# A change to a kernel

A Trainium2 kernel in raw Bass. Each change is traced through the code before it is run; then its result is given, and at the end why.

## The inputs

The reference program's inputs, by name, type and shape:

~~~text
L0_attn_x: float32 [1, 8192, 512]
L0_attn_wq: float32 [512, 512]
L0_attn_bq: float32 [512]
L0_attn_wk: float32 [512, 512]
L0_attn_bk: float32 [512]
L0_attn_wv: float32 [512, 512]
L0_attn_bv: float32 [512]
L0_attn_wbeta: float32 [512, 16]
L0_attn_bbeta: float32 [16]
L0_attn_wo: float32 [512, 512]
L0_attn_bo: float32 [512]
L0_attn_w1: float32 [512, 2048]
L0_attn_b1: float32 [2048]
L0_attn_w2: float32 [2048, 512]
L0_attn_b2: float32 [512]
L0_attn_ln1_scale: float32 [512]
L0_attn_ln2_scale: float32 [512]
L0_ffn_Win: float32 [512, 64]
L0_ffn_bin_: float32 [64]
L0_ffn_W1: float32 [64, 16]
L0_ffn_b1: float32 [64, 16]
L0_ffn_W2: float32 [64, 16]
L0_ffn_b2: float32 [64]
L0_ffn_Wout: float32 [64, 512]
L0_ffn_bout: float32 [512]
~~~

## The kernel

This version passes the check below. Parts that the changes do not touch are left out, as marked.

~~~python
from contextlib import ExitStack
import concourse.bass as bass
import concourse.mybir as mybir
import numpy as np
F32 = mybir.dt.float32
F32R = mybir.dt.float32r
ALU = mybir.AluOpType
ACT = mybir.ActivationFunctionType
AX = mybir.AxisListType
P = 128
D = 512
NF = D // P
HEADS, HD = 16, 32
GROUPS = HEADS // 4
# ... lines 15 to 19 left out
CH = 32
NC = SUP // CH
NU = GROUPS * NC
TC = TOK // CH
TU = GROUPS * TC
K2, V2, Q2, P2, B2 = range(5)
# ... lines 26 to 40 left out
PROJ = [("b", 0)] + [(k, g4) for g4 in range(GROUPS) for k in ("v", "q", "k")]
# ... lines 42 to 45 left out
NG = 2 * GROUPS
def solver_slots(systems):
    slots = [[] for _ in range(2 * NC * systems)]
    turn = 1200
    for s in range(1, systems):
        steps = [("turn", n, turn) for n in range(GROUPS)]
# ... lines 52 to 54 left out
        steps += [("back", n, turn) for n in range(GROUPS)]
        begin, end = max(0, 2 * (NC * (s - 1) - 8)), 2 * (NC * s - 8)
        share = sum(w for _, _, w in steps) / (end - begin - 1)
        credit, at = 0, 0
        for half in range(begin, end):
            credit += share
            while at < len(steps) and (credit > 0 or half == end - 1):
                credit -= steps[at][2]
                slots[half].append((s - 1, *steps[at][:2]))
                at += 1
    return slots
def macaron(nc, a, consts, out, x1_d, z_d, heads_d, lt_d, xt_d):
    T = a["L0_attn_x"].shape[1]
    NT, NS = T // TOK, T // SUP
    CHUNKS = NS * NC
    NBLK = T // P
# ... lines 71 to 85 left out
    def heads(b):
        return b.rearrange("p h j -> p (h j)")
    with ExitStack() as top:
        def sems(names):
            return [top.enter_context(nc.semaphore(n)) for n in names.split()]
        def sbuf(stack, name, shape, dt=F32):
            return stack.enter_context(nc.sbuf_tensor(name, shape, dt))
        bank = [top.enter_context(nc.psum_tensor(f"bank{i}", [P, 512], F32)) for i in range(8)]
# ... lines 94 to 102 left out
        rs_x1 = sbuf(top, "rs_x1", [P, NBLK])
        nm_x1 = sbuf(top, "nm_x1", [P, NBLK])
# ... lines 105 to 113 left out
        with ExitStack() as st:
            kb2 = [sbuf(st, f"kb{i}", [P, TC, GROUPS, CH]) for i in range(2)]
            vb = sbuf(st, "vb", [P, TC, GROUPS, CH])
            qk = sbuf(st, "qk", [P, 2, TC, GROUPS, CH])
            pb = sbuf(st, "pb", [P, TC, GROUPS, CH])
            rawk = sbuf(st, "rawk", [P, TC, GROUPS, CH])
            kbuf = sbuf(st, "kbuf", [P, TC, GROUPS, CH])
            ltb = sbuf(st, "ltb", [P, TC, GROUPS, CH])
            sq = sbuf(st, "sq", [P, TC, CH])
            bs = sbuf(st, "bs", [P, TC, CH])
            bg1 = [sbuf(st, f"bg{i}", [P, TC, GROUPS]) for i in range(2)]
# ... lines 125 to 130 left out
            bias = {n: sbuf(st, f"b{n}", [P, GROUPS]) for n in KINDS}
# ... lines 132 to 159 left out
        def group_in(t):
            n, r = divmod(t - AT0, EACH0)
            return n if r == 0 and 0 <= n < GROUPS else None
# ... lines 163 to 176 left out
        def sp_project(e):
# ... lines 178 to 186 left out
            def slot(t, k):
                return heads_d[t * TC:(t + 1) * TC, :, k, :].rearrange("c p x -> p c x")
# ... lines 189 to 193 left out
            def store_q(t):
                e.wait_ge(a_ev, 13 * t + PROJ_AT["q", 3] + 1)
                e.dma_start(slot(t, Q2), chunked(qk[:, 0, :, :, :])).then_inc(d_q, 16)
# ... lines 197 to 199 left out
            def store_b(t):
                e.wait_ge(o_kb, 4 * t + 4)
                e.dma_start(slot(t, B2), chunked(kbuf[:, :, :, :])).then_inc(d_b, 16)
# ... lines 203 to 227 left out
            for h in range(4):
                e.dma_start(bbeta[32 * h:32 * h + GROUPS, :],
# ... lines 230 to 256 left out
        def pe_project(e):
# ... lines 258 to 261 left out
            def turn_x(t, f):
# ... lines 263 to 265 left out
                for b in range(NB):
                    m = e.transpose(bank[bk][:, b * P:(b + 1) * P], Y[t % 2][:, b, f * P:(f + 1) * P], ident)
                m.then_inc(p_xt, 1)
                released[bk] = a_xT, 4 * t + f + 1
            def turn_h(t, f):
# ... lines 271 to 273 left out
                for b in range(NB):
                    m = e.transpose(bank[bk][:, b * P:(b + 1) * P], Y[t % 2][:, b, f * P:(f + 1) * P], ident)
                m.then_inc(p_ht, 1)
                released[bk] = v_lo, 4 * t + f + 1
            def hidden(t):
                e.wait_ge(a_xT, 4 * t + 4)
                bank_free(WIN_BANK)
                for f in range(NF):
                    m = e.matmul(bank[WIN_BANK][:, :], win[:, f, :], xT1[:, f, :], start=f == 0, stop=f == NF - 1)
                m.then_inc(p_win, 1)
                released[WIN_BANK] = a_relu, 8 * t + 8
            def ffn_out(t):
                e.wait_ge(v_g, 8 * t + 8)
                for b in range(NB):
                    bk = 6 + b % 2
                    bank_free(bk)
                    e.matmul(bank[bk][:, :], g1[:, b * P:(b + 1) * P], wout[:, :],
                             start=True, stop=True).then_inc(p_wout, 1)
                    released[bk] = v_x1, 4 * t + b + 1
            def project(t, j):
# ... lines 294 to 298 left out
                elif t == 0 and g4 == 0:
                    e.wait_ge(v_wlo, 4 * KINDS.index(kind) + 4)
                for f in range(NF):
# ... lines 302 to 304 left out
                    m = product(e, bank[bk][:, :], (w[0][:, f, c], w[1][:, f, c]),
# ... lines 306 to 308 left out
            def gram(t, n):
# ... lines 310 to 314 left out
                for i in range(8):
                    for h in range(4):
                        r, c = slice(32 * h, 32 * h + 32), 8 * (n % 2) + i
                        m = e.matmul(bank[bk][r, i * WIDE:(i + 1) * WIDE].rearrange("p (s i) -> p s i", s=2),
# ... lines 319 to 332 left out
            for t in range(NT):
# ... lines 334 to 339 left out
                for g4 in range(1, GROUPS):
# ... lines 341 to 349 left out
                for what, n in TURNS:
                    if what == "g":
                        gram(t, n)
                    elif what == "h" and t + 1 < NT:
                        turn_h(t + 1, n)
                    elif what == "x" and t + 2 < NT:
# ... lines 356 to 358 left out
        def act_project(e):
# ... lines 360 to 373 left out
            def x_turned(t, f):
# ... lines 375 to 382 left out
                e.activation(xT1[:, f, :], bank[X_BANK[f]][:, :], ACT.Copy).then_inc(a_xT, 1)
            def h_turned(t, f):
# ... lines 385 to 390 left out
                e.activation(hT1[0][:, f, :], bank[H_BANK[f]][:, :], ACT.Copy,
                             scale=ln1[:, f:f + 1]).then_inc(a_hi, 1)
            def relus(t, *hs):
                for h in hs:
# ... lines 395 to 400 left out
                    e.activation(relu1[h % 2][:, :], bank[WIN_BANK][:, :], ACT.Relu, bias=b1t[:, h:h + 1],
                                 scale=w1t[:, h:h + 1]).then_inc(a_relu, 1)
            def evict(t, j):
# ... lines 404 to 407 left out
                if kind == "b":
                    if t:
                        proj_free(t, j)
                    e.activation(proj[slot][:, :], bank[bk][:, :], ACT.Sigmoid,
                                 bias=bbeta[:, 0:1]).then_inc(a_ev, 1)
                elif kind == "v":
                    proj_free(t, j)
                    e.activation(proj[slot][:, :], bank[bk][:, :], ACT.Identity,
                                 bias=bias[kind][:, g4:g4 + 1]).then_inc(a_ev, 1)
                elif kind == "q":
# ... lines 418 to 420 left out
                    e.activation(qk[:, 0, :, g4, :], blocks(bank[bk][:, :]), ACT.Identity,
                                 bias=bias[kind][:, g4:g4 + 1]).then_inc(a_ev, 1)
                else:
                    if t:
                        e.wait_ge(p_gram, NG * (t - 1) + 2 * g4 + 2)
                    elif g4 == 0:
                        e.wait_ge(v_wb, 1)
                    e.activation(rawk[:, :, g4, :], blocks(bank[bk][:, :]), ACT.Identity,
                                 bias=bias[kind][:, g4:g4 + 1]).then_inc(a_ev, 1)
            def proj_free(t, j):
# ... lines 431 to 436 left out
                elif m >= 0:
# ... lines 438 to 444 left out
            def split(i):
                e.wait_ge(d_stage[i % 8], 16 * (i // 8 + 1))
                e.activation(pieces1[i][1], stage1[i % 8], ACT.Copy).then_inc(a_whi, 1)
# ... lines 448 to 459 left out
            e.activation(wout[:, :], wout[:, :], ACT.Copy, scale=0.5).then_inc(a_half, 1)
            e.activation(boutb[:, :], boutb[:, :], ACT.Copy, scale=0.5).then_inc(a_half, 1)
# ... lines 462 to 467 left out
            e.activation(wp["b"][0][:, :, :], wbeta, ACT.Copy).then_inc(a_wb, 1)
            split(0)
            relus(0, 4, 5)
            split(1)
            relus(0, 6, 7)
            for i in range(2, 7):
                split(i)
            norm1(0, 0)
            norm1(0, 1)
            split(7)
            norm1(0, 2)
            norm1(0, 3)
            split(8)
            for f in range(NF):
                h_turned(0, f)
            split(9)
            split(10)
            norm0(1, 0)
            split(11)
# ... lines 487 to 490 left out
            for t in range(NT):
# ... lines 492 to 531 left out
                for what, n in TURNS:
                    if what == "h" and t + 1 < NT:
                        h_turned(t + 1, n)
                    elif what == "x" and t + 2 < NT:
                        x_turned(t + 2, n)
            square(NT - 1, 3)
        def dve_project(e):
# ... lines 539 to 570 left out
            def add_ffn(t):
                for b in range(NB):
                    e.wait_ge(p_wout, 4 * t + b + 1)
                    e.wait_ge(v_xb, 4 * t + b + 1)
                    e.tensor_tensor(X[t % 2][:, b, :], bank[6 + b % 2][:, :], X[t % 2][:, b, :],
# ... lines 576 to 602 left out
            def h_low(t, f):
                e.wait_ge(a_hi, 4 * t + f + 1)
                e.scalar_tensor_tensor(hT1[1][:, f, :], bank[H_BANK[f]][:, :], ln1[:, f:f + 1], hT1[0][:, f, :],
# ... lines 606 to 626 left out
            def scale_k(t, g4):
# ... lines 628 to 634 left out
                e.tensor_tensor(K, K, nrm[:, u].unsqueeze(2).broadcast_to([P, TC, HD]), ALU.mult).then_inc(v_kn, 1)
# ... lines 636 to 642 left out
            def mask(t, n):
                g4, c = n // 2, slice(8 * (n % 2), 8 * (n % 2) + 8)
                gb = bank[6 + n % 2][:, :].rearrange("p (u s i) -> p u s i", s=2, i=CH)
# ... lines 646 to 665 left out
            def split(i):
                e.wait_ge(a_whi, i + 1)
                e.tensor_tensor(pieces1[i][2], stage1[i % 8], pieces1[i][1], ALU.subtract).then_inc(v_wlo, 1)
# ... lines 669 to 679 left out
            for h in range(4):
                e.tensor_copy(wbeta[:, :, 32 * h:32 * h + GROUPS], wbraw[:, :, h:HEADS:4]).then_inc(v_wbc, 1)
            e.wait_ge(a_wb, 1)
            e.tensor_tensor(wp["b"][1][:, :, :], wbeta, wp["b"][0][:, :, :], ALU.subtract).then_inc(v_wb, 1)
            split(0)
            sums(0, 4, 5)
            split(1)
            sums(0, 6, 7)
            split(2)
            add_ffn(0)
            split(3)
            stats_x1(0, 0)
            stats_x1(0, 1)
            split(4)
# ... lines 694 to 696 left out
            split(5)
            shift1(0)
            split(6)
            scale_h(0, 0)
            scale_h(0, 1)
            split(7)
            scale_h(0, 2)
            scale_h(0, 3)
            split(8)
# ... lines 706 to 709 left out
            split(9)
# ... lines 711 to 713 left out
            split(10)
            shift0(1)
            add_bout(1, 0)
            split(11)
            for b in range(1, NB):
                add_bout(1, b)
            for t in range(NT):
# ... lines 721 to 799 left out
                for what, n in TURNS:
                    if what == "g":
                        mask(t, n)
                    elif what == "h" and t + 1 < NT:
# ... lines 804 to 813 left out
        def pool_project(e):
# ... lines 815 to 829 left out
                e.tensor_tensor(ri[:, :], ri[:, :], neg_half, ALU.pow).then_inc(o_ri, 1)
            def betas(t):
                e.wait_ge(v_bs, t + 1)
                if t >= 2:
                    e.wait_ge(o_kb, 4 * (t - 1))
                e.tensor_copy(bg1[t % 2][:, :, :], bs[:, :, 0:GROUPS]).then_inc(o_bg, 1)
            def root(t, g4):
                e.wait_ge(v_nrm, 4 * t + g4 + 1)
                u = slice(g4 * TC, (g4 + 1) * TC)
                e.tensor_tensor(nrm[:, u], nrm[:, u], pos_half.broadcast_to([P, TC]), ALU.pow).then_inc(o_pow, 1)
            def beta_k(t, g4):
                e.wait_ge(v_kn, 4 * t + g4 + 1)
                e.wait_ge(o_bg, t + 1)
                if t:
                    e.wait_ge(d_b, 16 * t)
                    e.wait_ge(v_kbT, 4 * (t - 1) + g4 + 1)
                else:
                    e.wait_ge(v_wlo, 12)
                e.tensor_tensor(kbuf[:, :, g4, :], kb2[t % 2][:, :, g4, :],
                                bg1[t % 2][:, :, g4:g4 + 1].broadcast_to([P, TC, HD]), ALU.mult).then_inc(o_kb, 1)
            def solve0(n, k):
                j, base = k // 2 + 1, SOLVES0 * n
                rows = CH - 1 - j
                tt = tmp0[:, 0:rows * j].rearrange("p (i k) -> p i k", i=rows)
                if k == 0:
                    e.wait_ge(v_turn0, n + 1)
                    e.memset(diagonal0, 1.0)
                if k:
                    e.wait_ge(o_sol0, base + k)
                if k % 2 == 0:
                    e.tensor_tensor(tt, N0[:, j + 1:CH, j:j + 1].broadcast_to([P, rows, j]),
                                    N0[:, j:j + 1, 0:j].broadcast_to([P, rows, j]), ALU.mult).then_inc(o_sol0, 1)
                else:
                    e.tensor_tensor(N0[:, j + 1:CH, 0:j], N0[:, j + 1:CH, 0:j], tt, ALU.add).then_inc(o_sol0, 1)
            def system0(t, place):
                for n in range(GROUPS):
                    at = 4 * (t - AT0 - EACH0 * n) + place - 2
                    if 0 <= at < 10:
                        for k in range(6 * at, 6 * at + 6):
                            solve0(n, k)
            e.memset(b2t[:, :], 0.0).then_inc(o_zb2, 1)
            e.memset(wbeta, 0.0).then_inc(o_z, 1)
            e.memset(bbeta[:, :], 0.0).then_inc(o_z, 1)
            deviation0(0)
            deviation1(0)
            inverse(0)
            deviation0(1)
            for t in range(NT):
                betas(t)
                if t:
                    beta_k(t - 1, 2)
                    root(t - 1, 3)
                system0(t, 0)
                if t + 2 < NT:
                    deviation0(t + 2)
                if t:
                    beta_k(t - 1, 3)
                system0(t, 1)
                root(t, 0)
                beta_k(t, 0)
                if t + 1 < NT:
                    deviation1(t + 1)
                root(t, 1)
                if t + 1 < NT:
                    inverse(t + 1)
                beta_k(t, 1)
                system0(t, 2)
                root(t, 2)
                system0(t, 3)
            beta_k(NT - 1, 2)
            root(NT - 1, 3)
            beta_k(NT - 1, 3)
        with ExitStack() as st:
            wo = sbuf(st, "wo_hi", [P, NF, D], F32R), sbuf(st, "wo_lo", [P, NF, D], F32R)
            bo = sbuf(st, "bo", [P, D])
            ringA = sbuf(st, "ringA", [P, 4, 3, P])
            ringB = sbuf(st, "ringB", [P, 4, 3, P])
            lt = sbuf(st, "lt", [P, NC, GROUPS, CH])
            xt = [sbuf(st, f"xt{i}", [P, NC, GROUPS, CH]) for i in range(2)]
            sysf = sbuf(st, "sysf", [P, GROUPS, CH * (CH + 1)])
# ... lines 910 to 916 stand in the diff
        stage2 = [b[:, :] for b in x1b + zb]
        RK, RV, RX = range(3)
        RQ, RP, RB = range(3)
        sysb = sysf[:, :, 0:CH * CH].rearrange("p n (i j) -> p n i j", i=CH)
        diagonal = sysf[:, :, :].rearrange("p n (i x) -> p n i x", x=CH + 1)[:, :, :, 0]
        SLOTS = solver_slots(NS)
        SOLVES = 2 * (CH - 2)
        B_WO, B_R, B_DELTA, B_STATE, B_OUT = 0, (1, 3), (4, 5), 6, (7, 2)
        d_bo, d_lt = sems("d_bo d_lt")
        d_A, d_B = sems("d_A0 d_A1 d_A2 d_A3"), sems("d_B0 d_B1 d_B2 d_B3")
        d_x1b, d_z = sems("d_xb0 d_xb1"), sems("d_z0 d_z1")
        p_R, p_delta, p_state, p_o, p_wo = sems("p_R p_delta p_state p_o p_wo")
        a_wohi, a_delta, a_state, a_y2, a_ohi = sems("a_wohi a_delta a_state a_y2 a_ohi")
        v_turn, v_sol, v_back, v_olo, v_z = sems("v_turn v_sol v_back v_olo v_z")
        o_s0, o_sol, o_yb = sems("o_s0 o_sol o_yb")
        def pair_half(b, q):
            return b[:, :, q % 2 * 2 * CH:(q % 2 + 1) * 2 * CH]
        def pair_bank(q):
            return bank[B_OUT[q % 2]][:, 0:2 * P].rearrange("p (n t) -> p n t", n=GROUPS)
        def sp_delta(e):
            def load_system(s):
                if s >= 2:
                    e.wait_ge(v_turn, 4 * (s - 1))
                e.dma_start(lt[:, :, :, :], lt_d[s]).then_inc(d_lt, 16)
# ... lines 941 to 948 stand in the diff
                    e.wait_ge(v_back, 4 * s)
                e.dma_start(ringA[:, c % 4, RK:RV + 1, :], heads_d[chunk, :, K2:V2 + 1, :]).then_inc(d_A[c % 4], 16)
                if s:
                    e.dma_start(ringA[:, c % 4, RX, :],
                                xt[s % 2][:, chunk % NC, :, :].rearrange("p n i -> p (n i)")).then_inc(d_A[c % 4], 16)
                else:
                    e.dma_start(ringA[:, c % 4, RX, :],
# ... lines 956 to 963 stand in the diff
                    e.wait_ge(a_y2, blk - 1)
                elif blk == 0:
                    e.wait_ge(v_z, 16)
                e.dma_start(x1b[i][:, :], x1_d[blk * P:(blk + 1) * P, :]).then_inc(d_x1b[i], 16)
            def store_z(blk):
                e.wait_ge(v_z, 8 * blk + 24)
                e.dma_start(z_d[blk * P:(blk + 1) * P, :], zb[blk % 2][:, :]).then_inc(d_z[blk % 2], 16)
            for c in range(2):
                load_a(c)
            load_b(0)
            for c in range(2, 4):
                load_a(c)
            for c in range(1, 4):
                load_b(c)
            for k in range(NF):
                e.dma_start(stage2[k], a["L0_attn_wo"][k * P:(k + 1) * P, :]).then_inc(d_stage[k], 16)
            load_system(1)
            e.dma_start(bo[:, :], row(a["L0_attn_bo"], D)).then_inc(d_bo, 16)
            for c in range(4, 6):
                load_a(c)
            load_x1(0)
# ... lines 985 to 996 stand in the diff
                    store_z(blk - 2)
                if 1 <= blk and blk + 1 < NBLK:
# ... lines 999 to 1010 stand in the diff
            def tiles(out, lhsT, rhs, first):
                for n in range(GROUPS):
                    for h in range(4):
                        r = slice(32 * h, 32 * h + 32)
                        m = e.matmul(out[r, n, :], lhsT[r, n, :], rhs[r, n, :], start=first and n == 0, stop=True,
                                     skip_group_check=True)
                return m
            def split(b):
                return b.rearrange("p (n d) -> p n d", n=GROUPS)
            def place(j):
                return split(bank[B_DELTA[j // 2]][:, j % 2 * P:(j % 2 + 1) * P])
            def outputs(j):
                return pair_bank(j // 2)[:, :, j % 2 * CH:(j % 2 + 1) * CH]
            def values(j):
                tiles(place(j), split(ringA[:, j, RX, :]), split(ringA[:, j, RV, :]), j % 2 == 0)
            def keys(j):
                tiles(split(bank[B_R[j % 2]][:, 0:P]), split(ringA[:, j, RK, :]), split(ringA[:, j, RX, :]),
                      True).then_inc(p_R, 1)
            def ahead(j):
# ... lines 1030 to 1038 stand in the diff
                tiles(outputs(j), de[j % 2], split(ringB[:, j, RP, :]), False).then_inc(p_o, 1)
            def out_product(ks):
                for k in ks:
                    f, (x, y) = k // 3, ((0, 0), (0, 1), (1, 0))[k % 3]
                    m = e.matmul(bank[B_WO][:, :], oh[x][:, f, :], wo[y][:, f, :], start=k == 0, stop=k == 11)
                    if k == 11:
                        m.then_inc(p_wo, 1)
            e.wait_ge(done1, 5)
            e.wait_ge(o_s0, 1)
            e.matmul(bank[B_STATE][:, 0:P], heads(sT[0][:, :, :]), heads(sT[0][:, :, :]), start=True, stop=True)
# ... lines 1049 to 1061 stand in the diff
                        e.wait_ge(a_state, now)
# ... lines 1063 to 1106 stand in the diff
        def act_delta(e):
            def keys(c):
                e.wait_ge(p_R, c + 1)
                m = e.activation(heads(nR[c % 2][:, :, :]), bank[B_R[c % 2]][:, 0:P], ACT.Copy, scale=-1.0)
                if c == 0:
                    m.then_inc(a_state, 2)
            def delta(c):
                e.wait_ge(p_delta, c + 1)
                e.activation(heads(de[c % 2][:, :, :]), bank[B_DELTA[(c // 2) % 2]][:, c % 2 * P:(c % 2 + 1) * P],
# ... lines 1116 to 1124 stand in the diff
                i = blk % 2
                e.wait_ge(d_x1b[i], 16 * (blk // 2 + 1))
                if blk >= 2:
                    e.wait_ge(d_z[i], 16 * (blk // 2))
                e.activation(zb[i][:, :], x1b[i][:, :], ACT.Identity, bias=nm_x1[:, blk:blk + 1],
                             scale=rs_x1[:, blk:blk + 1]).then_inc(a_y2, 1)
            def split_wo(k):
# ... lines 1132 to 1154 stand in the diff
            def turn(s, n):
                if n == 0:
                    e.wait_ge(d_lt, 16 * (s + 1))
                if s:
                    e.wait_ge(v_back, 4 * (s - 1) + n + 1)
                e.transpose(sysb[:, n, :, :], lt[:, :, n, :].rearrange("p c i -> p i c")).then_inc(v_turn, 1)
            def back(s, n):
                e.wait_ge(v_sol, SOLVES * (s + 1))
                if n == 0:
                    e.wait_ge(o_sol, (SOLVES + 1) * (s + 1))
                    if s >= 2:
                        for j in range(4):
                            e.wait_ge(d_A[j], 32 * (NC // 4) * s)
                e.transpose(xt[(s + 1) % 2][:, :, n, :].rearrange("p c i -> p i c"), sysb[:, n, :, :]).then_inc(v_back, 1)
            def solve(s, kind, j):
                rows, n = CH - 1 - j, SOLVES * s + 2 * (j - 1)
                N = sysb[:, 0:3, :, :]
                tt = tmp[:, 0:3, 0:rows * j].rearrange("p n (i k) -> p n i k", i=rows)
                if kind == "mul":
                    if j == 1:
                        e.wait_ge(v_turn, 4 * s + 4)
                    else:
                        e.wait_ge(v_sol, n)
                    e.tensor_tensor(tt, N[:, :, j + 1:CH, j:j + 1].broadcast_to([P, 3, rows, j]),
                                    N[:, :, j:j + 1, 0:j].broadcast_to([P, 3, rows, j]), ALU.mult).then_inc(v_sol, 1)
                else:
                    e.wait_ge(v_sol, n + 1)
                    e.tensor_tensor(N[:, :, j + 1:CH, 0:j], N[:, :, j + 1:CH, 0:j], tt, ALU.add).then_inc(v_sol, 1)
            def solver(c, half):
                for s, kind, j in SLOTS[2 * c + half]:
                    if kind == "turn":
                        turn(s, j)
                    elif kind == "back":
                        back(s, j)
                    else:
                        solve(s, kind, j)
            def low(q):
                e.wait_ge(a_ohi, q + 1)
                e.tensor_tensor(pair_half(oh[1], q), pair_bank(q), pair_half(oh[0], q), ALU.subtract).then_inc(v_olo, 4)
            def add_out(blk):
                i = blk % 2
                e.wait_ge(p_wo, blk + 2)
                e.wait_ge(o_yb, blk + 1)
                e.tensor_tensor(zb[i][:, :], bank[B_WO][:, :], zb[i][:, :], ALU.add).then_inc(v_z, 8)
            e.wait_ge(done1, 5)
            e.memset(oh[0][:, :, :].bitcast(F32), 0.0)
            e.memset(oh[1][:, :, :].bitcast(F32), 0.0).then_inc(v_olo, 8)
            for k in range(NF):
                e.wait_ge(a_wohi, k + 1)
                m = e.tensor_tensor(wo[1][:, k, :], stage2[k], wo[0][:, k, :], ALU.subtract)
# ... lines 1205 to 1218 stand in the diff
            def solve(s, kind, j):
                rows, n = CH - 1 - j, (SOLVES + 1) * s + 2 * j - 1
                N = sysb[:, 3, :, :]
                tt = tmp[:, 3, 0:rows * j].rearrange("p (i k) -> p i k", i=rows)
                if kind == "mul":
                    if j == 1:
                        e.wait_ge(v_turn, 4 * s + 4)
                        e.memset(diagonal, 1.0).then_inc(o_sol, 1)
                    else:
                        e.wait_ge(o_sol, n)
                    e.tensor_tensor(tt, N[:, j + 1:CH, j:j + 1].broadcast_to([P, rows, j]),
                                    N[:, j:j + 1, 0:j].broadcast_to([P, rows, j]), ALU.mult).then_inc(o_sol, 1)
                else:
                    e.wait_ge(o_sol, n + 1)
                    e.tensor_tensor(N[:, j + 1:CH, 0:j], N[:, j + 1:CH, 0:j], tt, ALU.add).then_inc(o_sol, 1)
            def solver(c, half):
                for s, kind, j in SLOTS[2 * c + half]:
                    if kind in ("mul", "add"):
                        solve(s, kind, j)
            def add_bo(blk):
                i = blk % 2
                e.wait_ge(a_y2, blk + 1)
                if blk == 0:
# ... lines 1242 to 1247 stand in the diff
                if at == 1 and blk:
                    add_bo(blk - 1)
                solver(c, 0)
                solver(c, 1)
            add_bo(NBLK - 1)
        with ExitStack() as st:
            w1 = sbuf(st, "w1_hi", [P, NF, DFF], F32R), sbuf(st, "w1_lo", [P, NF, DFF], F32R)
            w2 = sbuf(st, "w2_hi", [P, NM, D], F32R), sbuf(st, "w2_lo", [P, NM, D], F32R)
            b1m = sbuf(st, "b1m", [P, NM])
            ln2 = sbuf(st, "ln2", [P, NF])
            b2b = sbuf(st, "b2b", [P, D])
            hT3 = sbuf(st, "h2_hi", [P, NF, TOK], F32R), sbuf(st, "h2_lo", [P, NF, TOK], F32R)
            xT3 = sbuf(st, "x2T", [P, NF, TOK])
            Z = [sbuf(st, f"Z{i}", [P, NB, D]) for i in range(2)]
            H = sbuf(st, "H", [P, NB, D])
            gl = [sbuf(st, f"gl{i}", [P, TOK]) for i in range(2)]
            gh = [(sbuf(st, f"gh{i}", [P, TOK], F32R), sbuf(st, f"glo{i}", [P, TOK], F32R)) for i in range(2)]
            g3 = sbuf(st, "g3", [P, TOK])
            stats3 = sbuf(st, "stats3", [P, NB, 6])
            mv3 = sbuf(st, "mv3", [P, NB, 2])
            rs3 = sbuf(st, "rs3", [P, NB])
            nm3 = sbuf(st, "nm3", [P, NB])
            ss3 = sbuf(st, "ss3", [P, NB])
            relu3 = [sbuf(st, f"relu3{i}", [P, TOK]) for i in range(2)]
        stage3 = [xT3[:, f, :] for f in range(NF)] + [Z[1][:, b, :] for b in range(NB)]
        pieces3 = []
        for n in range(4):
            c = slice(n * D, (n + 1) * D)
            pieces3 += [(a["L0_attn_w1"][k * P:(k + 1) * P, c], w1[0][:, k, c], w1[1][:, k, c]) for k in range(NF)]
            pieces3 += [(a["L0_attn_w2"][m * P:(m + 1) * P, :], w2[0][:, m, :], w2[1][:, m, :])
                        for m in range(4 * n, 4 * n + 4)]
        NP3 = len(pieces3)
        d_H, d_w3 = sems("d_H d_w3")
        SMALL3 = 16 * 3
        p_ht3, p_xt3, p_up, p_down = sems("p_ht3 p_xt3 p_up p_down")
        a_whi3, a_ss, a_hi3, a_xT3, a_gl, a_gh, a_y3, a_relu3 = sems(
            "a_whi3 a_ss a_hi3 a_xT3 a_gl a_gh a_y3 a_relu3")
        v_wlo3, v_ms, v_hs, v_lo3, v_gl, v_x2, v_bn3, v_ag3, v_nm3, v_g3, v_o = sems(
            "v_wlo3 v_ms v_hs v_lo3 v_gl v_x2 v_bn3 v_ag3 v_nm3 v_g3 v_o")
        o_ms, o_zx, o_sb, o_rs3, o_xb3 = sems("o_ms o_zx o_sb o_rs3 o_xb3")
        def sp_dense(e):
            def load_z(t):
                if t >= 2:
                    e.wait_ge(d_x1[t % 2], 16 * ((NT + t) // 2))
                if t == 1:
                    e.wait_ge(v_wlo3, NP3)
                e.dma_start(Z[t % 2][:, :, :], z_v[t]).then_inc(d_x[t % 2], 16)
            def load_x1(t):
                e.wait_ge(p_ht3, 4 * t + 4)
                if t:
                    e.wait_ge(p_xt3, 4 * t)
                e.dma_start(H[:, :, :], x1_v[t]).then_inc(d_H, 16)
            def store(t):
                e.wait_ge(v_o, 4 * t + 4)
                e.dma_start(out_v[t], Z[t % 2][:, :, :]).then_inc(d_x1[t % 2], 16)
            load_z(0)
            e.dma_start(b1m[:, :], a["L0_attn_b1"].rearrange("(g p) -> p g", p=P), **SHORT).then_inc(d_w3, 16)
            e.dma_start(ln2[:, :], a["L0_attn_ln2_scale"].rearrange("(g p) -> p g", p=P), **SHORT).then_inc(d_w3, 16)
            e.dma_start(b2b[:, :], row(a["L0_attn_b2"], D)).then_inc(d_w3, 16)
            for i in range(NP3):
                if i >= 8:
                    e.wait_ge(v_wlo3, i - 8 + 1)
                e.dma_start(stage3[i % 8], pieces3[i][0]).then_inc(d_stage[i % 8], 16)
            for t in range(NT):
                load_x1(t)
                if t:
                    store(t - 1)
                if t + 1 < NT:
                    load_z(t + 1)
            store(NT - 1)
            e.wait_ge(d_x1[0], 16 * NT)
            e.wait_ge(d_x1[1], 16 * NT)
        def pe_dense(e):
            released = {}
            def bank_free(bk):
                if bk in released:
                    e.wait_ge(*released[bk])
            def turn_h(t, f):
                bk = 6 + f % 2
                e.wait_ge(v_hs, 4 * t + 4)
                bank_free(bk)
                for b in range(NB):
                    m = e.transpose(bank[bk][:, b * P:(b + 1) * P], H[:, b, f * P:(f + 1) * P], ident)
                m.then_inc(p_ht3, 1)
                released[bk] = v_lo3, 4 * t + f + 1
            def turn_x(t, f):
# ... lines 1334 to 1336 left out
                for b in range(NB):
                    m = e.transpose(bank[bk][:, b * P:(b + 1) * P], H[:, b, f * P:(f + 1) * P], ident)
                m.then_inc(p_xt3, 1)
                released[bk] = a_xT3, 4 * t + f + 1
            def hidden(t):
                e.wait_ge(a_xT3, 4 * t + 4)
                bank_free(6)
                for f in range(NF):
                    m = e.matmul(bank[6][:, :], win[:, f, :], xT3[:, f, :], start=f == 0, stop=f == NF - 1)
                m.then_inc(p_win, 1)
                released[6] = a_relu3, 8 * t + 8
            def ffn_out(t, b):
# ... lines 1349 to 1352 left out
                e.matmul(bank[bk][:, :], g3[:, b * P:(b + 1) * P], wout[:, :],
                         start=True, stop=True).then_inc(p_wout, 1)
                released[bk] = v_o, 4 * t + b + 1
            def up(t, m):
# ... lines 1357 to 1359 left out
                for f in range(NF):
# ... lines 1361 to 1364 left out
                    r = product(e, bank[bk][:, :], (w1[0][:, f, c], w1[1][:, f, c]),
# ... lines 1366 to 1368 left out
            def down(t, m):
# ... lines 1370 to 1373 left out
                for b in range(NB):
                    if m == 0:
                        bank_free(2 + b)
                    r = product(e, bank[2 + b][:, :], [x[:, b * P:(b + 1) * P] for x in gh[k]],
# ... lines 1378 to 1381 left out
            def ffn(t, m):
# ... lines 1383 to 1385 left out
                elif m == 6:
                    hidden(t)
                elif m in (8, 9):
# ... lines 1389 to 1409 left out
        def act_dense(e):
# ... lines 1411 to 1419 left out
            def h_turned(t, f):
# ... lines 1421 to 1426 left out
                e.activation(hT3[0][:, f, :], bank[6 + f % 2][:, :], ACT.Copy, scale=ln2[:, f:f + 1]).then_inc(a_hi3, 1)
            def gelu(t, m):
# ... lines 1429 to 1432 left out
                e.activation(gl[k][:, :], bank[k][:, :], ACT.Gelu_apprx_tanh, bias=b1m[:, m:m + 1]).then_inc(a_gl, 1)
# ... lines 1434 to 1436 left out
                e.activation(gh[k][0][:, :], gl[k][:, :], ACT.Copy).then_inc(a_gh, 1)
# ... lines 1438 to 1445 left out
            def x_turned(t, f):
# ... lines 1447 to 1452 left out
                e.activation(xT3[:, f, :], bank[6 + f % 2][:, :], ACT.Copy).then_inc(a_xT3, 1)
            def relus(t, *hs):
                for h in hs:
# ... lines 1456 to 1459 left out
                    e.activation(relu3[h % 2][:, :], bank[6][:, :], ACT.Relu, bias=b1t[:, h:h + 1],
                                 scale=w1t[:, h:h + 1]).then_inc(a_relu3, 1)
            def split(i):
                e.wait_ge(d_stage[i % 8], STAGED3[i % 8] + 16 * (i // 8 + 1))
                e.activation(pieces3[i][1], stage3[i % 8], ACT.Copy).then_inc(a_whi3, 1)
            def ffn(t, m):
# ... lines 1466 to 1468 left out
                elif m == 3:
                    normalize(t, 2)
                    normalize(t, 3)
                elif m in (4, 5):
                    x_turned(t, 2 * (m - 4))
                    x_turned(t, 2 * (m - 4) + 1)
                elif m == 6:
                    relus(t, 0, 1, 2, 3)
                elif m == 7:
# ... lines 1478 to 1483 left out
            for i in range(NP3):
                split(i)
# ... lines 1486 to 1501 left out
        def dve_dense(e):
# ... lines 1503 to 1509 left out
            def h_low(t, f):
                e.wait_ge(a_hi3, 4 * t + f + 1)
                e.scalar_tensor_tensor(hT3[1][:, f, :], bank[6 + f % 2][:, :], ln2[:, f:f + 1], hT3[0][:, f, :],
# ... lines 1513 to 1519 left out
            def add_mlp(t):
                e.wait_ge(p_down, NM * t + NM)
                e.wait_ge(o_sb, 4 * t + 4)
                for b in range(NB):
                    e.tensor_tensor(Z[t % 2][:, b, :], bank[2 + b][:, :], Z[t % 2][:, b, :], ALU.add).then_inc(v_x2, 1)
# ... lines 1525 to 1549 left out
            def add_ffn(t, b):
                e.wait_ge(p_wout, 4 * (NT + t) + b + 1)
                e.wait_ge(o_xb3, 4 * t + b + 1)
                e.tensor_tensor(Z[t % 2][:, b, :], bank[6 + b % 2][:, :], Z[t % 2][:, b, :], ALU.add).then_inc(v_o, 1)
            def split(i):
                e.wait_ge(a_whi3, i + 1)
                e.tensor_tensor(pieces3[i][2], stage3[i % 8], pieces3[i][1], ALU.subtract).then_inc(v_wlo3, 1)
            def ffn(t, m):
# ... lines 1558 to 1560 left out
                elif m == 1:
# ... lines 1562 to 1564 left out
                elif m == 2:
                    shift(t)
                elif m == 6:
                    sums(t, 0, 1, 2, 3)
                elif m == 7:
                    sums(t, 4, 5, 6, 7)
                elif m in (8, 9):
# ... lines 1572 to 1578 left out
            for i in range(NP3):
                split(i)
# ... lines 1581 to 1638 left out
        def _(e):
            sp_project(e)
            e.wait_ge(done1, 4)
            e.wait_ge(d_xt0, 16 * GROUPS)
# ... lines 1643 to 1649 left out
            for s in d_z:
                e.wait_ge(s, 16 * (NBLK // 2))
# ... lines 1652 to 1685 left out
def kernel(**inputs):
# ... lines 1687 to 1700 left out
    T = shape[1]
# ... lines 1702 to 1704 left out
    heads_d = nc.dram_tensor("heads_scratch", (T // CH, P, 5, GROUPS * CH), f32).ap()
    lt_d = nc.dram_tensor("lt_scratch", (T // SUP, P, NC, GROUPS, CH), f32).ap()
    xt_d = nc.dram_tensor("xt_scratch", (NC, P, GROUPS, CH), f32).ap()
    macaron(nc, args, consts, out, x1_d, z_d, heads_d, lt_d, xt_d)
    r = _run(nc, [arrays], core_ids=[0])
    return r.results[0]["out"]
~~~

## The check

Each version is built for the chip and then run in the instruction-level simulator with its race detector on. The run must end, and the outputs must be finite and agree with the reference within bounds. A version can fail by a data race, a semaphore race, a deadlock, NaN or inf, wrong values, a read of memory that it has not written, or a refusal by the build. The simulator fills memory that was never written with NaN and refuses most reads of bytes that still belong to an earlier tile.

## Change 1, to the kernel above

~~~diff
--- before.py
+++ after.py
@@ -910,7 +910,7 @@
             tmp = sbuf(st, "tmp", [P, GROUPS, 16 * 15])
             nR = [sbuf(st, f"nR{i}", [P, GROUPS, CH]) for i in range(2)]
             de = [sbuf(st, f"de{i}", [P, GROUPS, HD]) for i in range(2)]
-            sT = [sbuf(st, f"sT{i}", [P, GROUPS, HD]) for i in range(2)]
+            sT = [sbuf(st, f"sT{i}", [P, GROUPS, HD]) for i in range(4)]
             oh = sbuf(st, "oT_hi", [P, GROUPS, P], F32R), sbuf(st, "oT_lo", [P, GROUPS, P], F32R)
             x1b = [sbuf(st, f"x1b{i}", [P, D]) for i in range(2)]
             zb = [sbuf(st, f"zb{i}", [P, D]) for i in range(2)]
@@ -941,8 +941,8 @@
             def load_a(c):
                 chunk = c if c < CHUNKS else c - 4
                 s = chunk // NC
-                if c > 4 and c % 4 == 0:
-                    e.wait_ge(p_o, c - 4)
+                if c >= 4 and c % 4 < 2:
+                    e.wait_ge(p_delta, max(1, c - 4))
                 elif c >= 4:
                     e.wait_ge(p_R, c - 3)
                 if s and c % NC == 0:
@@ -956,8 +956,8 @@
                                 xt_d[chunk].rearrange("p n i -> p (n i)")).then_inc(d_A[c % 4], 16)
             def load_b(c):
                 if c >= 4:
-                    e.wait_ge(p_o, c - 3)
-                e.dma_start(ringB[:, c % 4, :, :], heads_d[c, :, Q2:B2 + 1, :]).then_inc(d_B[c % 4], 16)
+                    e.wait_ge(p_o, c - 2)
+                e.dma_start(ringB[:, c % 4, :, :], heads_d[c if c < CHUNKS else c - 4, :, Q2:B2 + 1, :]).then_inc(d_B[c % 4], 16)
             def load_x1(blk):
                 i = blk % 2
                 if blk >= 2:
@@ -985,12 +985,14 @@
             load_x1(1)
             for blk in range(NBLK + 1):
                 c = 4 * blk
-                if c + 6 < CHUNKS + 2:
+                if c + 6 < CHUNKS + 4:
                     load_a(c + 6)
-                if c + 4 < CHUNKS:
+                if blk and c + 3 < CHUNKS:
+                    load_b(c + 3)
+                if c + 7 < CHUNKS + 4:
+                    load_a(c + 7)
+                if c + 4 <= CHUNKS:
                     load_b(c + 4)
-                if c + 7 < CHUNKS + 2:
-                    load_a(c + 7)
                 if c % NC == 12 and c // NC + 2 < NS:
                     load_system(c // NC + 2)
                 if blk >= 2:
@@ -999,12 +1001,11 @@
                     load_x1(blk + 1)
                 if c + 5 < CHUNKS:
                     load_b(c + 5)
+                if c + 8 < CHUNKS + 4:
+                    load_a(c + 8)
+                if c + 6 < CHUNKS:
                     load_b(c + 6)
-                if c + 8 < CHUNKS + 2:
-                    load_a(c + 8)
-                if c + 7 < CHUNKS:
-                    load_b(c + 7)
-                if c + 9 < CHUNKS + 2:
+                if c + 9 < CHUNKS + 4:
                     load_a(c + 9)
             store_z(NBLK - 1)
         def pe_delta(e):
@@ -1030,9 +1031,9 @@
                 values(j)
                 keys(j)
             def delta(j):
-                tiles(place(j), nR[j % 2], sT[j % 2], False).then_inc(p_delta, 1)
+                tiles(place(j), nR[j % 2], sT[j], False).then_inc(p_delta, 1)
             def out_state(j):
-                tiles(outputs(j), sT[j % 2], split(ringB[:, j, RQ, :]), j % 2 == 0)
+                tiles(outputs(j), sT[j], split(ringB[:, j, RQ, :]), j % 2 == 0)
             def state(j):
                 tiles(split(bank[B_STATE][:, 0:P]), split(ringB[:, j, RB, :]), de[j % 2], False).then_inc(p_state, 1)
             def out_delta(j):
@@ -1049,13 +1050,18 @@
             for j in range(2):
                 e.wait_ge(d_A[j], 32)
                 ahead(j)
+            e.wait_ge(d_A[2], 32)
+            e.wait_ge(d_A[3], 32)
+            e.wait_ge(d_B[0], 16)
+            e.wait_ge(d_B[3], 16)
             with e.register("now") as now, e.register("out") as out, e.register("slot_a") as slot_a, \
-                    e.register("next_a") as next_a, e.register("slot_b") as slot_b:
+                    e.register("next_a") as next_a, e.register("slot_b") as slot_b, e.register("next_b") as next_b:
                 e.reg_mov(now, 1)
                 e.reg_mov(out, 4)
-                e.reg_mov(slot_a, 32)
+                e.reg_mov(slot_a, 64)
                 e.reg_mov(next_a, 64)
                 e.reg_mov(slot_b, 16)
+                e.reg_mov(next_b, 32)
                 with nc.Fori(0, NBLK, 1, engines=bass.OrderedEngineSet([mybir.EngineType.PE]),
                              hint_back_edge=True, head_slot={mybir.EngineType.PE: 0}):
                     for j in range(4):
@@ -1063,44 +1069,51 @@
                         e.reg_add(now, now, 1)
                         delta(j)
                         if j == 0:
-                            e.wait_ge(d_B[0], slot_b)
+                            ahead(2)
+                        elif j == 1:
+                            ahead(3)
+                        elif j == 2:
+                            out_state(1)
+                            out_delta(1)
+                            e.wait_ge(d_A[0], next_a)
+                            e.reg_add(next_a, next_a, 32)
+                            keys(0)
+                        else:
+                            out_state(2)
+                            out_delta(2)
+                            keys(1)
+                        e.wait_ge(a_delta, now)
+                        if j in (1, 2):
+                            e.wait_ge(d_B[j], slot_b)
+                        e.reg_add(now, now, 1)
+                        state(j)
+                        if j == 0:
+                            out_state(3)
+                            out_delta(3)
+                        elif j == 1:
                             e.wait_ge(v_olo, out)
                             e.reg_add(out, out, 4)
-                        out_state(j)
-                        if j == 0:
+                            out_state(0)
+                            out_delta(0)
+                        elif j == 2:
+                            values(0)
+                            e.wait_ge(v_olo, out)
+                            e.wait_ge(v_z, out)
+                            e.reg_add(out, out, 4)
+                            out_product(range(0, 6))
+                            e.wait_ge(d_B[3], slot_b)
+                            e.reg_add(slot_b, slot_b, 16)
+                            e.wait_ge(d_A[1], slot_a)
+                        else:
+                            values(1)
+                            out_product(range(6, 12))
                             e.wait_ge(d_A[2], slot_a)
                             e.wait_ge(d_A[3], slot_a)
                             e.reg_add(slot_a, slot_a, 32)
-                            ahead(2)
-                        elif j == 1:
-                            keys(3)
-                        elif j == 2:
-                            e.wait_ge(d_A[0], next_a)
-                            e.wait_ge(d_A[1], next_a)
-                            e.reg_add(next_a, next_a, 32)
-                            keys(0)
-                            out_product(range(4, 8))
-                        elif j == 3:
-                            values(0)
-                        e.wait_ge(a_delta, now)
-                        if j < 3:
-                            e.wait_ge(d_B[j + 1], slot_b)
-                        e.reg_add(now, now, 1)
-                        if j == 2:
-                            e.reg_add(slot_b, slot_b, 16)
-                        state(j)
-                        out_delta(j)
-                        if j == 0:
-                            values(3)
-                        elif j == 1:
-                            e.wait_ge(v_olo, out)
-                            e.wait_ge(v_z, out)
-                            e.reg_add(out, out, 4)
-                            out_product(range(0, 4))
-                        elif j == 2:
-                            out_product(range(8, 12))
-                        else:
-                            ahead(1)
+                            e.wait_ge(d_B[0], next_b)
+                            e.reg_add(next_b, next_b, 16)
+            out_state(3)
+            out_delta(3)
             e.wait_ge(v_olo, 2 * CHUNKS + 8)
             e.wait_ge(v_z, 2 * CHUNKS + 8)
             out_product(range(12))
@@ -1116,9 +1129,9 @@
                              ACT.Copy).then_inc(a_delta, 2)
             def state(c):
                 e.wait_ge(p_state, c + 1)
-                e.activation(heads(sT[(c + 1) % 2][:, :, :]), bank[B_STATE][:, 0:P], ACT.Copy).then_inc(a_state, 2)
+                e.activation(heads(sT[(c + 1) % 4][:, :, :]), bank[B_STATE][:, 0:P], ACT.Copy).then_inc(a_state, 2)
             def high(q):
-                e.wait_ge(p_o, 2 * q + 2)
+                e.wait_ge(p_o, 2 * q + 3)
                 e.wait_ge(p_wo, q // 2 + 1)
                 e.activation(pair_half(oh[0], q), pair_bank(q), ACT.Copy).then_inc(a_ohi, 1)
             def normalize(blk):
@@ -1132,23 +1145,22 @@
                 e.wait_ge(d_stage[k], STAGED2 + 16)
                 e.activation(wo[0][:, k, :], stage2[k], ACT.Copy).then_inc(a_wohi, 1)
             e.wait_ge(done1, 5)
-            e.wait_ge(o_s0, 1)
+            e.wait_ge(o_s0, 3)
             keys(0)
             for c in range(CHUNKS):
                 blk, at = divmod(c, 4)
-                if at == 3:
-                    high(2 * blk)
                 delta(c)
                 if c + 1 < CHUNKS:
                     keys(c + 1)
-                if at == 0 and blk:
-                    high(2 * blk - 1)
                 state(c)
+                if at < 2 and blk:
+                    high(2 * blk - 2 + at)
                 if c == 0:
                     for k in range(NF):
                         split_wo(k)
                 if at == 0 and blk:
                     normalize(blk - 1)
+            high(CHUNKS // 2 - 2)
             high(CHUNKS // 2 - 1)
             normalize(NBLK - 1)
         def dve_delta(e):
@@ -1205,14 +1217,14 @@
             m.then_inc(v_z, 16)
             for c in range(CHUNKS):
                 blk, at = divmod(c, 4)
-                if at == 0 and blk:
-                    low(2 * blk - 1)
-                if at == 3:
-                    low(2 * blk)
-                    if blk:
-                        add_out(blk - 1)
+                if at == 0 and blk >= 2:
+                    add_out(blk - 2)
                 solver(c, 0)
+                if at < 2 and blk:
+                    low(2 * blk - 2 + at)
                 solver(c, 1)
+            add_out(NBLK - 2)
+            low(CHUNKS // 2 - 2)
             low(CHUNKS // 2 - 1)
             add_out(NBLK - 1)
         def pool_delta(e):
@@ -1242,6 +1254,8 @@
                     e.wait_ge(d_bo, 16)
                 e.tensor_tensor(zb[i][:, :], zb[i][:, :], bo[:, :], ALU.add).then_inc(o_yb, 1)
             e.wait_ge(done1, 5)
+            e.memset(sT[3][:, :, :], 0.0).then_inc(o_s0, 1)
+            e.memset(de[1][:, :, :], 0.0).then_inc(o_s0, 1)
             e.memset(sT[0][:, :, :], 0.0).then_inc(o_s0, 1)
             for c in range(CHUNKS):
                 blk, at = divmod(c, 4)
~~~

### Trace

1. Inventory, in diff order.
- `sT` grows from 2 to 4 buffers.
- `load_a`: slots 0 and 1 wait on `p_delta`; the index runs to CHUNKS+3.
- `load_b`: waits `p_o >= c - 2`; its index wraps past CHUNKS.
- SP loop: the order and bounds of the loads.
- PE helpers: `sT[j]` replaces `sT[j % 2]`.
- PE prologue and loop: waits on `d_A[2]`, `d_A[3]`, `d_B[0]`, `d_B[3]`; new register `next_b`; outputs run one chunk late; a tail `out_state(3)`, `out_delta(3)`.
- ACT: `sT[(c + 1) % 4]`; `high` waits `p_o >= 2 * q + 3`; `o_s0` wait 1 becomes 3; `high` moves.
- DVE: `low` and `add_out` move later.
- Pool: memsets of `sT[3]` and `de[1]`, each incrementing `o_s0`, placed before the memset of `sT[0]`.

2. Space. Two more `sT` buffers cost 2 * 4 * 32 * 4 = 1024 bytes per partition. The total cannot be formed from the printed lines. The growth is small.

3. `p_o` numbering. In trip 0, `out_delta` runs for 3 (a dummy), 0, 1, 2; in trip 1 for chunks 3, 4, 5, 6. Chunk c therefore completes at `p_o` = c + 2. `high(q)` needs chunk 2q+1, so 2q+3, which is the line. `load_b(c)` needs chunk c-4 finished, so c-2, which is the line. `state(c-4)` and `out_state(c-4)`, the other readers of ringB, are issued before `out_delta(c-4)` on PE, and the skill's TensorE page says matmuls complete in program order. Both agree.

4. `load_a`. Slot 0 for chunk 4b+4 has its last read in `values(0)` at j=2 of trip b; the next `p_delta` increment is chunk 4b+3's, count 4b+4. The refill c = 4b+8 waits c-4 = 4b+4. Slot 1's last read is `values(1)` at j=3; the next increment is count 4b+5, and c = 4b+9 waits 4b+5. For c=4 and c=5 the wait is 1, and `ahead(0)` and `ahead(1)` precede the first delta. Slots 2 and 3 wait on `p_R` for chunk c-4, whose `keys` follow its `values`. No slot is overwritten early.

5. Do the PE register waits match the loads? `slot_a` starts at 64: in trip 0, j=2 needs `d_A[1]` = 64 (chunk 5), and the end needs `d_A[2]`, `d_A[3]` = 64 (chunks 6, 7). `next_a` = 64 is for `d_A[0]`, chunk 4. In the last trip these ask for chunks CHUNKS to CHUNKS+3, which the SP bound `CHUNKS + 4` issues: at blk = NBLK-1, c+6 to c+9 is CHUNKS+2 to CHUNKS+5, and the conditions stop at CHUNKS+3. `next_b` = 32 needs chunk 4 in `d_B[0]`, and in the last trip the wrapped load of chunk CHUNKS, issued by `if c + 4 <= CHUNKS`. `slot_b` = 16 covers `d_B[1..3]`. Chunk 7's load into slot 3 comes at blk=1 through `load_b(c + 3)` and waits `p_o >= 5`, which trip 1 j=0 gives without needing that load. Counts meet.

6. PSUM banks. `ahead(2)` at j=0 opens bank 5 again; ACT's earlier reads of it precede the `a_state` wait. `values(0)` at j=2 opens bank 4 after `a_delta` for chunk 2, so chunks 0 and 1 have been evicted. `keys(0)` at j=2 writes bank 1 after `a_state` of chunk 1; ACT issues `keys(2)` before `state(1)`, and ACT is FIFO. The dummy `out_state(3)` adds zero products into bank 2's odd columns; `outputs(2)` at j=3 opens the bank with start and clears the bits, so chunk 3 overwrites the leftovers. No bank conflict appears here.

7. Output pairs. Trip 1, j=1: `out` is 12, and `v_olo` begins at 8 and reaches 12 with `low(0)`, before bank 7 is written again. At j=2: `out` is 16, which is `low(1)`, and `v_z` is 16 from the memsets. In trip 2, j=2, `out` is 24: `add_out(0)` at DVE c=8 gives 16+8. It needs `p_wo` 2, given at the end of trip 1. In the tail, 2*CHUNKS+8 equals 8 + 4*CHUNKS/2 for `v_olo` and 16 + 8*(NBLK-1) for `v_z`. `high(2)` waits `p_wo >= 2` before overwriting `oh`. No cycle shows.

8. State buffers. `state(c)` writes `sT[(c+1)%4]`. The slot's previous reader is `out_state` of chunk c-3, issued on PE during chunk c-2, ahead of `p_state` c+1. `de[c%2]` is written by `delta(c)` after `p_delta` c+1. Its former reader `out_delta(c-2)` is issued at chunk c-1, after that chunk's delta and before chunk c's delta, so `p_delta` c+1 covers it.

9. Initial zeros. Who writes `sT[3]` and `de[1]` before the dummy outputs of trip 0? Pool does. ACT waits `e.wait_ge(o_s0, 3)`, then `keys(0)` increments `a_state` by 2, and PE waits `a_state` >= 1 before the loop's first delta. That chain covers the dummy outputs, and also `delta(0)` reading `sT[0]`.

10. Is there a reader of `sT[0]` ahead of that chain? In `pe_delta`, no hunk covers these lines:
`e.wait_ge(done1, 5)`
`e.wait_ge(o_s0, 1)`
`e.matmul(bank[B_STATE][:, 0:P], heads(sT[0][:, :, :]), heads(sT[0][:, :, :]), start=True, stop=True)`
Pool's order is now `sT[3]` (`o_s0` = 1), `de[1]` (2), `sT[0]` (3). Before the change the only `o_s0` increment was that of `sT[0]`, so 1 was enough. Now the value 1 says only that `sT[3]` is zero. PE may read `sT[0]` as both matmul operands while Pool has two memsets still to finish.

11. Does anything else order the pair? `done1 >= 5` comes before Pool's memsets as well, so it says nothing about them. The `a_state` chain comes later than the matmul. All three increments come from one engine, so the semaphore's own count is not ambiguous; the fault lies in the bytes of `sT[0]`. The read and the write are unordered on every run. If the read comes first, leftover bytes of phase one (or NaN) enter bank 6 as the initial state, which the later accumulations keep.

12. Weighing. The ring, bank and output counts hold where printed. The fault is the PE wait left at `o_s0 >= 1` while the memset of `sT[0]` became the third increment. It lies at the very start of the second phase, before any later trouble could matter. The race detector should report Pool's memset of `sT[0]` against PE's matmul. A read of stale or unwritten bytes is the second possibility, if that check fires first. The forecast is a data race.

Verdict before the run: it fails with a data race (chance of passing: 4 in 100).

### Result

The version failed with a data race.

~~~text
RaceCondition: Single-core race (core 0)
READ(sT0) without proper synchronization with prior op WRITE(sT0) which is Pool instruction #479, but this READ is only synchronized with Pool instructions through #477.
Prior Instruction I-16530 :  PL Memset out=[dt.float32@sT0_set:[[128, 128], [1, 128]]] mode=Const constant=0  update:S[o_s0]++1
Current Instruction I-27128 :  PE Matmult wait:S[o_s0]>=1 out=[dt.float32@bank6_set:[[512, 128], [1, 128]]] in=[dt.float32@sT0_set:[[128, 128], [1, 128]], dt.float32@sT0_set:[[128, 128], [1, 128]]] start_tensor_calc=True stop_tensor_calc=True tile_size=(128, 128) tile_position=(0, 0) 
~~~

## Trying a fix

Step 10 found it: the message's WRITE(sT0), Pool instruction #479, is the memset whose `o_s0` increment is now the third, while PE's Matmult waits `S[o_s0]>=1` and is synchronized only through #477. PE's wait must count to 3, as ACT's already does.

~~~diff
--- before.py
+++ after.py
@@ -1046,5 +1046,5 @@
                         m.then_inc(p_wo, 1)
             e.wait_ge(done1, 5)
-            e.wait_ge(o_s0, 1)
+            e.wait_ge(o_s0, 3)
             e.matmul(bank[B_STATE][:, 0:P], heads(sT[0][:, :, :]), heads(sT[0][:, :, :]), start=True, stop=True)
             for j in range(2):
~~~

Pool increments `o_s0` once per memset, three in all, so a count of 3 is reachable and covers `sT[0]`, `sT[3]` and `de[1]`. Pool waits only for `done1` before them, so no cycle arises. No count or space changes. What remains is a fault hidden behind this early stop; the recounted ring, bank and output waits show none, though left-out lines keep some doubt. Chance of passing: 88 in 100.

The patched version passed the check.

The pass confirms that the race was the only fault the check could see; the patched version was not run on a chip. The patch cures the fault: PE now reads `sT[0]` after its memset. It gives up no hunk, but the matmul also waits for the memsets of `sT[3]` and `de[1]`, which it does not read. Issuing the `sT[0]` memset first would be another place to mend. No hunk was tested alone.

## Why change 1 failed

The deciding rule comes from the code and the message: a wait on a count covers only the increments up to that count. Before the change the printed code had a single increment, that of `sT[0]`, so 1 was enough.

A chip is exposed too. The Trainium skill's architecture page says engines run in parallel and meet only through semaphores, so PE could read leftover bytes. Such a chip run was not made.

The trace in hindsight. The forecast was right. Steps 10 and 11 decided it and hold. One detail of step 7 is false: the first 16 of `v_z` comes from `m.then_inc(v_z, 16)`, where `m` is the last `wo[1]` subtraction; the memsets raise `v_olo` by 8. The count of 16 itself holds. Step 12's doubt whether another report might come first is settled: the race was reported.

To carry over. When a change adds increments to an existing semaphore ahead of the original one, or in no fixed order with it, find every engine that waits on it and recount each wait, including waits in functions or lines that the diff leaves alone.
